# A change to a kernel

A Trainium2 kernel in raw Bass. Each change is traced through the code before it is run; then its result is given, and at the end why.

## The inputs

From the reference program:

~~~python
kernel_name = 'mk_perceiver_d2_seqx_r2_9aad09'
~~~

The reference program's inputs, by name, type and shape:

~~~text
x: float32 [16, 64, 512]
ctx_512: float32 [16, 1601, 256]
L0_xattn_Wq: float32 [512, 512]
L0_xattn_bq: float32 [512]
L0_xattn_Wk: float32 [256, 512]
L0_xattn_bk: float32 [512]
L0_xattn_Wv: float32 [256, 512]
L0_xattn_bv: float32 [512]
L0_xattn_Wo: float32 [512, 512]
L0_xattn_bo: float32 [512]
L0_attn_W_logA: float32 [16, 1, 32]
L0_attn_b_logA: float32 [16, 1]
L0_attn_W_XBC: float32 [16, 160, 32]
L0_attn_b_XBC: float32 [16, 160]
L0_attn_W_gate: float32 [16, 32, 32]
L0_attn_b_gate: float32 [16, 32]
L0_attn_W_out: float32 [512, 512]
L0_attn_b_out: float32 [512]
L0_ffn_router_w: float32 [16, 512]
L0_ffn_router_b: float32 [16]
L0_ffn_w1: float32 [2048, 512]
L0_ffn_b1: float32 [2048]
L0_ffn_w2: float32 [512, 2048]
L0_ffn_b2: float32 [512]
L1_xattn_Wq: float32 [512, 512]
L1_xattn_bq: float32 [512]
L1_xattn_Wk: float32 [256, 512]
L1_xattn_bk: float32 [512]
L1_xattn_Wv: float32 [256, 512]
L1_xattn_bv: float32 [512]
L1_attn_Wq: float32 [512, 64]
L1_attn_Wk: float32 [512, 64]
L1_attn_Wv: float32 [512, 512]
L1_ffn_w_gate: float32 [1536, 512]
L1_ffn_w_up: float32 [1536, 512]
L1_ffn_w_down: float32 [512, 1536]
~~~

## The kernel

This version passes the check below. Parts that the changes do not touch are left out, as marked.

~~~python
from contextlib import ExitStack
import numpy as np
import concourse.bass as bass
from concourse import mybir
F32 = mybir.dt.float32
BF16 = mybir.dt.bfloat16
ALU = mybir.AluOpType
ACT = mybir.ActivationFunctionType
AX = mybir.AxisListType.X
P = 128
B, L, D = 16, 64, 512
TOK = B * L
NT = TOK // P
KD = D // P
NK, CD = 1601, 256
KC = CD // P
H, DH = 16, D // 16
# ... lines 18 to 22 left out
QW = 401
QUARTERS = [(0, QW)] + [(QW + (QW - 1) * c, QW - 1) for c in range(3)]
NKP = 4 * QW
# ... lines 26 to 36 left out
QMAX = 32767.0
class Kit:
    def __init__(self, nc, d, out):
        self.nc, self.d, self.out = nc, d, out
        self.used = []
# ... lines 42 to 47 stand in the diff
    def sb(self, ctx, name, shape, dt=F32):
        return ctx.enter_context(self.nc.sbuf_tensor(name, shape, dt))
    def ps(self, ctx, name, shape, dt=F32):
        return ctx.enter_context(self.nc.psum_tensor(name, shape, dt))
    def sem(self, ctx, name):
        self.used.append(self.nc.alloc_semaphore(name=name))
        return self.used[-1]
    def tile_stats(self, dve, x, t, done):
        dve.wait_ge(*done)
# ... lines 57 to 65 left out
class Norm:
    def __init__(self, k, ctx, name, x, ident, banks, xT, loaded=None, xhat=None, split=None):
        self.split = split
        self.x, self.ident, self.banks, self.xT = x, ident, banks, xT
        self.loaded = loaded
        self.stats = k.sb(ctx, name + "_stats", [P, NT, 6]) if loaded else k.stats
        self.meanvar = k.sb(ctx, name + "_meanvar", [P, NT, 2])
        self.rstd = k.sb(ctx, name + "_rstd", [P, NT, 1])
        self.xhat = k.sb(ctx, name + "_xhat", [P, NT, D]) if xhat is None else xhat
        self.s_stats = k.sem(ctx, name + "_stats_done")
        self.small = k.sb(ctx, name + "_small", [P, 4, NT])
        self.s_var = k.sem(ctx, name + "_var_done")
        self.s_root = k.sem(ctx, name + "_root_done")
        self.s_hat = k.sem(ctx, name + "_xhat_done")
        self.s_low = k.sem(ctx, name + "_low_done")
        self.s_turned = k.sem(ctx, name + "_turned")
        self.s_xT = k.sem(ctx, name + "_xT_done")
    def on_vector(self, dve):
        before = NT if self.loaded else 0
# ... lines 85 to 93 left out
        dve.tensor_scalar(ve, self.meanvar[:, :, 1], EPS, None, ALU.add).then_inc(self.s_var, 1)
        dve.wait_ge(self.s_root, 1)
        dve.reciprocal(r, root).then_inc(self.s_var, 1)
        dve.wait_ge(self.s_var, 2)
        dve.tensor_tensor(u, r, r, ALU.mult).then_inc(self.s_var, 1)
        dve.wait_ge(self.s_var, 3)
        dve.tensor_tensor(u, u, ve, ALU.mult).then_inc(self.s_var, 1)
        dve.wait_ge(self.s_var, 4)
        dve.tensor_scalar(u, u, -0.5, 1.5, ALU.mult, ALU.add).then_inc(self.s_var, 1)
        dve.wait_ge(self.s_var, 5)
        dve.tensor_tensor(self.rstd[:, :, 0], r, u, ALU.mult).then_inc(self.s_var, 1)
        dve.wait_ge(self.s_var, 6)
        for t in range(NT):
            dve.tensor_scalar(self.xhat[:, t, :], self.x[:, t, :], self.meanvar[:, t, 0:1],
                              self.rstd[:, t, :], ALU.subtract, ALU.mult).then_inc(self.s_hat, 1)
    def on_tensor(self, pe):
        for t in range(NT):
            self.turn_on_tensor(pe, t)
    def turn_on_tensor(self, pe, t):
        pe.wait_ge(self.s_hat, t + 1)
        if t >= len(self.banks):
            pe.wait_ge(self.s_xT, t - len(self.banks) + 1)
        for j in range(KD):
            last = pe.transpose(self.banks[t % len(self.banks)][:, j * P:(j + 1) * P],
                                self.xhat[:, t, j * P:(j + 1) * P], self.ident[:])
        last.then_inc(self.s_turned, 1)
# ... lines 120 to 138 left out
def constants(k, ident, tri, low):
    nc = k.nc
    with ExitStack() as ctx:
        s_set = k.sem(ctx, "c_set")
# ... lines 143 to 145 left out
        def _(pool):
# ... lines 147 to 150 left out
            pool.affine_select(out=ident[:], in_=ident[:], compare_op=ALU.not_equal, fill=1.0, base=0,
                               pattern=[[-1, P]], channel_multiplier=1).then_inc(s_done, 1)
            pool.affine_select(out=tri[:], in_=tri[:], compare_op=ALU.is_ge, fill=0.0, base=0,
                               pattern=[[1, P]], channel_multiplier=-1).then_inc(s_done, 1)
            pool.wait_ge(s_done, 2)
            pool.affine_select(out=tri[:, L:P], in_=tri[:, L:P], compare_op=ALU.is_ge, fill=0.0, base=-L,
                               pattern=[[0, P - L]], channel_multiplier=1).then_inc(s_done, 1)
            pool.affine_select(out=low[:], in_=low[:], compare_op=ALU.is_ge, fill=FAR, base=0,
                               pattern=[[-1, P]], channel_multiplier=1).then_inc(s_done, 1)
            pool.wait_ge(s_done, 4)
            pool.affine_select(out=low[:, 0:L], in_=low[:, 0:L], compare_op=ALU.is_ge, fill=FAR, base=L - 1,
                               pattern=[[0, L]], channel_multiplier=-1).then_inc(s_done, 1)
            pool.wait_ge(s_done, 5)
def cross0_queries(k, ident, qT, wk, wv, bk):
    nc, d = k.nc, k.d
    with ExitStack() as ctx:
        x = k.sb(ctx, "q0_x", [P, NT, D])
        xT = k.sb(ctx, "q0_xT", [P, KD, TOK])
# ... lines 169 to 173 left out
        picks = k.sb(ctx, "q0_picks", [P, H, P], BF16)
        banks = [k.ps(ctx, f"q0_bank{n}", [P, 512]) for n in range(4)]
# ... lines 176 to 184 left out
        s_hi = k.sem(ctx, "q0_hi_done")
        s_lo = k.sem(ctx, "q0_lo_done")
        norm = Norm(k, ctx, "q0", x, ident, banks[0:2], xT,
                    lambda t: (s_x, 16) if t < NT // 2 else (s_x2, 16))
        block = ctx.enter_context(nc.Block())
        xv = d["x"].rearrange("(t p) n -> p t n", p=P)
        groups = [(m, c) for m in range(KD) for c in range(TOK // 512)]
# ... lines 192 to 205 left out
        def _(pool):
            pool.memset(picks[:], 0.0).then_inc(s_pick, 1)
            for n in range(3):
                pool.wait_ge(s_pick, n + 1)
                pool.affine_select(out=picks[:], in_=picks[:], compare_op=ALU.not_equal, fill=1.0, base=-32 * n,
                                   pattern=[[-1, H], [0, P]], channel_multiplier=1).then_inc(s_pick, 1)
        @block.vector
        def _(dve):
# ... lines 214 to 220 left out
            for n, (m, c) in enumerate(groups):
# ... lines 222 to 225 left out
                src = qf[:, n % 2, :].rearrange("p (b q) -> p b q", q=L)
# ... lines 227 to 245 left out
PROJ = []
# ... lines 247 to 254 left out
RING = 3
# ... lines 256 to 275 left out
def ring_events(b, p):
    g = RING_BASE[b] + sum(1 for s in PLANS[b][:p] for e in s if e[0] != "pv")
    groups = 0
# ... lines 279 to 287 left out
def cross0_batches(k, ident, qT, wk, wv, bk, catT, bvT, wo):
    nc, d = k.nc, k.d
    with ExitStack() as ctx:
        stage = k.sb(ctx, "x0_stage", [P, 2, KC, QW])
# ... lines 292 to 296 left out
        prob = k.sb(ctx, "x0_prob", [P, 2, NKP])
        pT = k.sb(ctx, "x0_pT", [P, 2, 2, NPT, P], BF16)
        spare = k.x[:].rearrange("p t n -> p (t n)")
# ... lines 300 to 304 left out
        zero = k.sb(ctx, "x0_zero", [P, KC])
# ... lines 306 to 432 left out
        def _(pe):
# ... lines 434 to 436 left out
            def project(n, b_next, g):
                kind, c, m = PROJ[n]
# ... lines 439 to 441 left out
                bank = ring[g % RING]
# ... lines 443 to 509 left out
        def _(act):
            def project_hi(n, par, g):
                kind, c, m = PROJ[n]
# ... lines 513 to 565 left out
        def _(dve):
# ... lines 567 to 570 left out
            def project_hi(n, par, g):
                kind, c, m = PROJ[n]
# ... lines 573 to 580 left out
            def project_lo(n, par, g):
                kind, c, m = PROJ[n]
# ... lines 583 to 608 left out
            for b, plan in enumerate(PLANS):
                for p in range(len(plan)):
# ... lines 611 to 615 left out
                    for e, g, vector in ring_events(b, p):
# ... lines 617 to 620 left out
                        elif e[0] == "out":
                            dve.wait_ge(ring_full, g + 1)
                            tok = slice(L * e[1], L * e[1] + L)
                            for n in range(4):
                                dve.tensor_scalar(catT[:, n // 2, n % 2, tok], ring[g % RING][:, L * n:L * n + L],
                                                  bvT[:, n:n + 1], None, ALU.add).then_inc((hi_done, s_cat, s_cat, ring_free)[n], 1)
                    if b < B:
                        inverse(pair)
def load_x_again(k, sp, x, s_in):
    sp.dma_start(x[:], k.d["x"].rearrange("(t p) n -> p t n", p=P)).then_inc(s_in, 16)
def cross0_output(k, x, catT, wo):
    nc, d = k.nc, k.d
    NB_O = 8
    with ExitStack() as ctx:
        bo = k.sb(ctx, "o0_bo", [P, D])
        banks = [k.ps(ctx, f"o0_bank{n}", [P, 512]) for n in range(8)]
        s_in = k.sem(ctx, "o0_in")
# ... lines 638 to 642 left out
        def _(sp):
            load_x_again(k, sp, x, s_in)
            sp.dma_start(bo[:], d["L0_xattn_bo"].partition_broadcast(P)).then_inc(s_in, 16)
            sp.wait_ge(s_in, 32)
# ... lines 647 to 656 left out
        def _(dve):
            dve.wait_ge(s_in, 32)
            for t in range(NT):
                dve.tensor_tensor(x[:, t, :], x[:, t, :], bo[:], ALU.add).then_inc(s_x, 1)
            for t in range(NT):
                dve.wait_ge(s_x, t + 1)
                dve.wait_ge(s_sum, t + 1)
                dve.tensor_tensor(x[:, t, :], x[:, t, :], banks[t % NB_O][:], ALU.add).then_inc(s_out, 1)
# ... lines 665 to 668 left out
def state_space(k, ident, tri, x):
    nc, d = k.nc, k.d
    with ExitStack() as ctx:
        xT = k.sb(ctx, "m_xT", [P, KD, TOK])
# ... lines 673 to 682 left out
        bO = k.sb(ctx, "m_bO", [P, D])
        part_rows = slice(0, 64 + H)
# ... lines 685 to 687 left out
        xn = k.sb(ctx, "m_xn", [P, NT, D])
        xb = k.sb(ctx, "m_xb", [P, 2, D])
# ... lines 690 to 696 left out
        rest = k.sb(ctx, "m_cum_rest", [P, TOK])
        middle = k.sb(ctx, "m_cum_middle", [P, TOK], BF16)
        decay = k.sb(ctx, "m_decay", [P, 2, 2, 4, P])
        dec = decay[:, 1]
# ... lines 701 to 706 stand in the diff
        s_b = k.sem(ctx, "m_b_in")
        s_p = k.sem(ctx, "m_p_full")
        s_pf = k.sem(ctx, "m_p_free")
        s_x = k.sem(ctx, "m_x_full")
# ... lines 711 to 713 left out
        s_gT = k.sem(ctx, "m_gT_done")
# ... lines 715 to 719 left out
        s_r = k.sem(ctx, "m_r_full")
# ... lines 721 to 725 left out
        s_xo = k.sem(ctx, "m_xo")
        s_out = k.sem(ctx, "m_out")
        norm = Norm(k, ctx, "m", x, ident, banks[0:2], xT)
# ... lines 729 to 732 left out
        GATE_FROM = len(steps) - 2 * KD
        def projected(t):
            return two[1 + t % 2][:].rearrange("p (b n) -> p b n", b=2)[:, :, 0:2 * XA].rearrange(
                "p b (g n) -> p b g n", g=2)
# ... lines 737 to 742 stand in the diff
            sp.dma_start(bX[:], d["L0_attn_bX"].partition_broadcast(P)).then_inc(s_w, 16)
            sp.dma_start(bA[:], d["L0_attn_bA"].partition_broadcast(P)).then_inc(s_w, 16)
            sp.dma_start(wB[:], d["L0_attn_WB"]).then_inc(s_w, 16)
            sp.dma_start(wC[:], d["L0_attn_WC"]).then_inc(s_w, 16)
# ... lines 747 to 749 left out
            sp.dma_start(bG[:], d["L0_attn_bG"]).then_inc(s_b, 16)
            sp.dma_start(bO[:], d["L0_attn_bO"].partition_broadcast(P)).then_inc(s_b, 16)
            sp.dma_start(sel3[:].rearrange("p h n -> p (h n)"), k.picks).then_inc(s_sel3, 16)
            sp.dma_start(wO[:], d["L0_attn_W_out"].rearrange("(g p) n -> p g n", p=P)).then_inc(s_b, 16)
# ... lines 754 to 759 stand in the diff
                pe.wait_ge(norm.s_xT, t + 1)
                if t >= 2:
                    pe.wait_ge(s_xb, t - 1)
                    pe.wait_ge(s_la, t - 1)
                for g in range(KD):
                    last = pe.matmul(banks[2 + 2 * (t % 2) + g // 2][:, XA * (g % 2):XA * (g % 2) + XA],
                                     xT[:, g, t * P:(t + 1) * P], wXA[:, g, :], start=True, stop=True)
                last.then_inc(s_x, 1)
            norm.turn_on_tensor(pe, 0)
            norm.turn_on_tensor(pe, 1)
            pe.wait_ge(s_w, 16 * 6)
            for t in range(NT):
                inputs(t)
                if t + 2 < NT:
                    norm.turn_on_tensor(pe, t + 2)
            def gate(n):
                if n >= 2:
                    pe.wait_ge(s_gT, n - 1)
                pe.matmul(banks[4 + n % 2], wG[:, n // 2, :], xT[:, n // 2, 512 * (n % 2):512 * (n % 2) + 512],
# ... lines 779 to 802 left out
            pe.wait_ge(s_gT, 2 * KD)
# ... lines 804 to 818 left out
            for n, (t, g) in enumerate(units):
# ... lines 820 to 828 left out
                last.then_inc(s_r, 1)
# ... lines 830 to 849 left out
        def _(act):
# ... lines 851 to 866 left out
            for n in range(len(units)):
                act.wait_ge(s_r, 2 * n + 1)
# ... lines 869 to 873 left out
        def _(dve):
            norm.on_vector(dve)
            dve.wait_ge(s_w, 16 * 6)
            for t in range(NT):
# ... lines 878 to 880 left out
                dve.tensor_tensor(xb[:, t % 2, :].rearrange("p (b g n) -> p b g n", b=2, g=2), projected(t)[:, :, :, 0:P],
                                  bX[:].rearrange("p (b g n) -> p b g n", b=2, g=2), ALU.add).then_inc(s_xb, 1)
                dve.tensor_tensor(la[:, t, :].rearrange("p (b g n) -> p b g n", b=2, g=2), projected(t)[:, :, :, P:XA],
                                  bA[:].rearrange("p (b g n) -> p b g n", b=2, g=2), ALU.add).then_inc(s_la, 1)
            dve.wait_ge(s_la, NT)
            dve.wait_ge(s_zero, 1)
# ... lines 887 to 889 left out
            dve.tensor_scalar(barred[:], tri[:].unsqueeze(1).broadcast_to([P, 4, P]), -BARRED, BARRED,
                              ALU.mult, ALU.add).then_inc(s_bar, 1)
            dve.wait_ge(s_c, 1)
            for n in range(2):
# ... lines 894 to 897 left out
                dve.tensor_tensor(rest[part_rows, c], sums, cum3[part_rows, c], ALU.subtract).then_inc(s_cumT, 1)
# ... lines 899 to 902 left out
                dve.tensor_tensor(cum3[low_, c], rest[low_, c], middle[low_, c], ALU.subtract).then_inc(s_cumT, 1)
                dve.wait_ge(s_cumT, 6 * n + 5)
                dve.tensor_scalar(minus3[part_rows, c], cum3[part_rows, c], -1.0, None, ALU.mult).then_inc(s_cumT, 1)
            dve.wait_ge(s_b, 16 * 5)
            for n in range(2 * KD):
                dve.wait_ge(s_g, n + 1)
                dve.tensor_scalar(gT[:, n // 2, 512 * (n % 2):512 * (n % 2) + 512], banks[4 + n % 2],
                                  bG[:, n // 2:n // 2 + 1], None, ALU.add).then_inc(s_gT, 1)
            for t in range(NT):
                dve.tensor_tensor(x[:, t, :], x[:, t, :], bO[:], ALU.add).then_inc(s_xo, 1)
            def gated(n):
                t, g = units[n]
                dve.wait_ge(s_y, n + 1)
                dve.tensor_tensor(yg[:, g, t * P:(t + 1) * P], banks[6 + n % 2][:, 0:P],
                                  gT[:, g, t * P:(t + 1) * P], ALU.mult).then_inc(s_yg, 1)
            def mixed(n):
                dve.wait_ge(s_dec, n + 1)
                dve.wait_ge(s_r, 2 * (n + 1))
                if n >= 2:
                    dve.wait_ge(s_y, n - 1)
                for r in range(2):
                    last = dve.tensor_tensor(mix[:, n % 2, r::2, :], dec[:, n % 2, r::2, :],
                                             banks[2 + 2 * (n % 2) + r][:, 0:2 * P].rearrange("p (a i) -> p a i", a=2),
                                             ALU.mult)
                last.then_inc(s_mix, 1)
            for n, (t, g) in enumerate(units):
# ... lines 929 to 931 left out
            for n in range(len(units) - 3, len(units)):
                gated(n)
            for t in range(NT):
                dve.wait_ge(s_xo, NT)
# ... lines 936 to 978 stand in the diff
        b1 = k.sb(ctx, "f_b1", [P, NB])
        b2 = k.sb(ctx, "f_b2", [P, D])
# ... lines 981 to 1008 stand in the diff
        s_masked = k.sem(ctx, "f_masked_done")
        s_hhi = k.sem(ctx, "f_h_hi_done")
        s_hlo = k.sem(ctx, "f_h_lo_done")
        s_y = k.sem(ctx, "f_y_full")
        s_xo = k.sem(ctx, "f_x_bias")
# ... lines 1014 to 1039 stand in the diff
                                   h[:, 0, blk, 512 * c:512 * c + 512], ALU.subtract).then_inc(s_hlo, 1)
                for i in dq.fronts(n):
                    dq.multiply_on_gpsimd(pool, i)
            for i in range(dq.EARLY, dq.count):
# ... lines 1044 to 1064 stand in the diff
            def masks(n):
                blk, c = groups[n]
                if n >= 2:
# ... lines 1068 to 1093 stand in the diff
                    pe.wait_ge(s_out, t - 1)
                for i, (hh, hw) in enumerate(TERMS):
                    for j in range(NB):
                        last = pe.matmul(banks[t % 2][:], h[:, hh, j, t * P:(t + 1) * P], w2[:, hw, j, :],
                                         start=(i == 0 and j == 0), stop=(i == 2 and j == NB - 1))
                    if i == 2:
                        last.then_inc(s_y, 1)
                    for p in dq.turns(len(groups) + 3 * t + i):
                        dq.turn_on_tensor(pe, p)
        @block.scalar
        def _(act):
            def high(n):
                blk, c = groups[n]
# ... lines 1107 to 1117 stand in the diff
                    act.wait_ge(s_masked, n - 1)
                nc.scalar.activation(act_out[:, n % 2, :], banks[3 + n % 3][:], ACT.Relu,
                                     bias=b1[:, blk:blk + 1]).then_inc(s_relu, 1)
                if n >= 1:
                    high(n - 1)
                for i in dq.turns(n - 1):
                    dq.high_on_scalar(act, i)
            high(len(groups) - 1)
            for i in range(dq.count):
                if dq.turn_at(i) >= len(groups) - 1:
                    dq.high_on_scalar(act, i)
        @block.vector
# ... lines 1130 to 1180 stand in the diff
                    dq.front_on_vector(dve, i)
            dve.wait_ge(s_xo, NT)
            for t in range(NT):
                for slot in range(len(groups) + 3 * t, len(groups) + 3 * t + 3):
                    for i in dq.turns(slot - 1):
                        dq.low_on_vector(dve, i)
                    for i in dq.fronts(slot):
                        dq.front_on_vector(dve, i)
                dve.wait_ge(s_y, t + 1)
                dve.tensor_tensor(x[:, t, :], x[:, t, :], banks[t % 2][:], ALU.add).then_inc(s_out, 1)
                k.tile_stats(dve, x, t, (s_out, t + 1))
            for i in dq.turns(len(groups) + 3 * NT - 1):
                dq.low_on_vector(dve, i)
# ... lines 1194 to 1204 left out
def cross1_queries(k, ident, x, qk, cq, cT, cT_in, cn, cn_in):
    nc, d = k.nc, k.d
    with ExitStack() as ctx:
        xT = k.sb(ctx, "yq_xT", [P, KD, TOK])
# ... lines 1209 to 1214 left out
        banks = [k.ps(ctx, f"yq_bank{n}", [P, 512]) for n in range(8)]
        wide = [banks[n] for n in (2, 3, 5)]
        s_in = k.sem(ctx, "yq_in")
# ... lines 1218 to 1223 left out
        norm = Norm(k, ctx, "yq", x, ident, banks[0:2], xT)
        block = ctx.enter_context(nc.Block())
        groups = [(m, c) for c in range(2) for m in range(KD)]
        kgroups = [(m, c) for c in range(2) for m in range(KC)]
        @block.sync
        def _(sp):
            sp.dma_start(wq[:], d["L1_xattn_Wq"].rearrange("(j p) n -> p j n", p=P)).then_inc(s_in, 16)
            sp.dma_start(wkT[:], d["L1_xattn_WkT"].rearrange("(j p) n -> p j n", p=P)).then_inc(s_in, 16)
            sp.dma_start(bq[:], d["L1_xattn_bq"]).then_inc(s_in, 16)
            sp.dma_start(bk[:], d["L1_xattn_bk"]).then_inc(s_in, 16)
            sp.dma_start(bv[:], d["L1_xattn_bv"].partition_broadcast(P)).then_inc(s_in, 16)
# ... lines 1235 to 1241 left out
            sp.wait_ge(s_in, 80)
        @block.tensor
        def _(pe):
            norm.on_tensor(pe)
            pe.wait_ge(s_in, 80)
# ... lines 1247 to 1287 left out
def cross1_batches(k, ident, x, qk, cq, cT, cT_in, cn, cn_in):
    nc, d = k.nc, k.d
    with ExitStack() as ctx:
        qs = k.sb(ctx, "y_qs", [P, 2, KC, P])
        cqs = k.sb(ctx, "y_cqs", [P, 2])
        prob = k.sb(ctx, "y_prob", [P, 2, NK])
# ... lines 1294 to 1297 left out
        stat = k.sb(ctx, "y_stat", [P, 2, 4])
# ... lines 1299 to 1308 left out
        s_e = k.sem(ctx, "y_exp_done")
# ... lines 1310 to 1320 left out
        def _(sp):
            def load(u, par, ready):
# ... lines 1323 to 1327 left out
                for s in () if one else range(2):
                    src = ctxT[:, bass.ds(2 * u + s, 1)].rearrange("p a j n -> p (a j) n")
# ... lines 1330 to 1334 left out
                for s in () if one else range(2):
                    src = ctxN[:, bass.ds(2 * u + s, 1)].rearrange("p a n -> p (a n)")
# ... lines 1337 to 1465 left out
def self1(k, ident, low, x, wug, wd, w_in):
    nc, d = k.nc, k.d
    with ExitStack() as ctx:
        xT = k.sb(ctx, "s_xT", [P, KD, TOK])
# ... lines 1470 to 1472 left out
        v = k.sb(ctx, "s_v", [P, NT, D])
        sc = k.sb(ctx, "s_sc", [P, NT, P])
        prob = k.sb(ctx, "s_prob", [P, NT, P])
        pT = k.sb(ctx, "s_pT", [P, NT, P])
        stat = k.sb(ctx, "s_stat", [P, 4, NT])
        banks = [k.ps(ctx, f"s_bank{n}", [P, 512]) for n in range(8)]
        s_in = k.sem(ctx, "s_in")
        s_q = k.sem(ctx, "s_q_full")
        s_qc = k.sem(ctx, "s_q_done")
        s_v = k.sem(ctx, "s_v_full")
# ... lines 1483 to 1487 left out
        s_e = k.sem(ctx, "s_exp_done")
        s_t = k.sem(ctx, "s_turned")
        s_tc = k.sem(ctx, "s_turned_done")
        s_r = k.sem(ctx, "s_inv_done")
        s_o = k.sem(ctx, "s_o_full")
        s_x = k.sem(ctx, "s_x_done")
        norm = Norm(k, ctx, "sn", x, ident, banks[0:2], xT)
# ... lines 1495 to 1505 left out
        def _(pe):
# ... lines 1507 to 1514 left out
            def values(t):
# ... lines 1516 to 1520 left out
                last.then_inc(s_v, 1)
# ... lines 1522 to 1533 left out
            for t in range(NT):
                pe.wait_ge(s_e, t + 1)
# ... lines 1536 to 1544 left out
        def _(act):
            norm.on_scalar(nc, act)
            for t in range(NT):
                act.wait_ge(s_v, t + 1)
                nc.scalar.copy(v[:, t, :], banks[t % 2][:]).then_inc(s_vc, 1)
            act.wait_ge(s_b, 1)
            for t in range(NT):
                nc.scalar.activation(prob[:, t, :], sc[:, t, :], ACT.Exp, bias=stat[:, 1, t:t + 1],
                                     scale=float(DQ) ** -0.5, accum_out=stat[:, 2, t:t + 1]).then_inc(s_e, 1)
        @block.vector
        def _(dve):
# ... lines 1556 to 1560 left out
            for t in range(NT):
                dve.tensor_tensor(sc[:, t, :], banks[6 + t // 4][:, P * (t % 4):P * (t % 4) + P], low[:],
                                  ALU.add).then_inc(s_sc, 1)
            dve.wait_ge(s_sc, NT)
            dve.tensor_reduce(stat[:, 0, :], sc[:], AX, ALU.max).then_inc(s_m, 1)
            dve.wait_ge(s_m, 1)
            dve.tensor_scalar(stat[:, 1, :], stat[:, 0, :], -float(DQ) ** -0.5, None, ALU.mult).then_inc(s_b, 1)
# ... lines 1568 to 1571 left out
            dve.wait_ge(s_e, NT)
            dve.reciprocal(stat[:, 3, :], stat[:, 2, :]).then_inc(s_r, 1)
            dve.wait_ge(s_r, 1)
            for t in range(NT):
                dve.wait_ge(s_o, t + 1)
                dve.scalar_tensor_tensor(x[:, t, :], banks[2 + t % 4][:], stat[:, 3, t:t + 1], x[:, t, :],
                                         ALU.mult, ALU.add).then_inc(s_x, 1)
                k.tile_stats(dve, x, t, (s_x, t + 1))
NF = 1536
MF = NF // P
QB = 32
WCOLS = NF * D // P
# ... lines 1584 to 1593 stand in the diff
        self.s_in = [k.sem(ctx, f"w_in{n}") for n in range(self.SLOTS)]
        self.s_unit = k.sem(ctx, "w_units")
        self.s_back = k.sem(ctx, "w_scaled")
        self.s_turn = k.sem(ctx, "w_turned")
        self.s_hi = k.sem(ctx, "w_high")
        self.s_lo = k.sem(ctx, "w_low")
        self.s_out = [k.sem(ctx, f"w_out{n}") for n in range(self.PARTS)]
        self.pieces = []
        for n, name in enumerate(self.MATRICES):
            src = k.d[name].rearrange("(o p) c -> p o c", p=P)
            for a in range(MF):
                j, og = (a // (MF // 4), a % (MF // 4)) if n < 2 else (a, 0)
                c0 = (j * NF if n < 2 else 512 * j) + 512 * og
                self.pieces.append((src[:, 4 * og:4 * og + 4, P * j:P * j + P], k.scratch[name][:, :, c0:c0 + 512]))
        self.count = len(self.pieces)
    def front_at(self, i):
        return self.FIRST + 2 * i if i < self.EARLY else 32 + i - self.EARLY
    def turn_at(self, i):
        return min(self.front_at(i) + 4, 33) if i < self.EARLY else self.front_at(i) + 1
# ... lines 1613 to 1615 left out
        return [i for i in range(self.count) if self.turn_at(i) == slot]
    def on_sync(self, sp):
        def load(i):
            if i >= self.SLOTS:
# ... lines 1620 to 1626 stand in the diff
            if i + self.SLOTS < self.count:
                load(i + self.SLOTS)
            sp.wait_ge(self.s_lo, i + 1)
            sp.dma_start(self.pieces[i][1], self.parts[:, i % self.PARTS]).then_inc(self.s_out[i % self.PARTS], 16)
        for n in range(self.PARTS):
            sp.wait_ge(self.s_out[n], 16 * (self.count // self.PARTS))
    def front_on_vector(self, dve, i):
# ... lines 1634 to 1636 left out
        dve.wait_ge(self.s_in[i % self.SLOTS], 16 * (i // self.SLOTS + 1))
        if i >= self.SLOTS:
            dve.wait_ge(self.s_back, i - self.SLOTS + 1)
        dve.tensor_reduce(s, blocks, AX, ALU.max, apply_absolute_value=True).then_inc(self.s_unit, 1)
        dve.wait_ge(self.s_unit, 6 * i + 1)
        dve.tensor_scalar(s, s, 1.0 / 7.0, 1e-12, ALU.mult, ALU.max).then_inc(self.s_unit, 1)
        dve.wait_ge(self.s_unit, 6 * i + 2)
        dve.reciprocal(inv, s).then_inc(self.s_unit, 1)
        dve.wait_ge(self.s_unit, 6 * i + 3)
        dve.tensor_tensor(blocks, blocks, inv.unsqueeze(2).broadcast_to([P, 512 // QB, QB]),
                          ALU.mult).then_inc(self.s_unit, 1)
        dve.wait_ge(self.s_unit, 6 * i + 4)
        dve.tensor_scalar(w, w, ROUND, None, ALU.add).then_inc(self.s_unit, 1)
        dve.wait_ge(self.s_unit, 6 * i + 5)
        dve.tensor_scalar(w, w, ROUND, 7.0, ALU.subtract, ALU.min).then_inc(self.s_unit, 1)
    def multiply_on_gpsimd(self, pool, i):
        blocks = self.w[:, i % self.SLOTS, :].rearrange("p (b n) -> p b n", n=QB)
        pool.wait_ge(self.s_unit, 6 * i + 6)
        pool.tensor_tensor(blocks, blocks, self.scale[:, i % self.SLOTS, 0].unsqueeze(2).broadcast_to([P, 512 // QB, QB]),
                           ALU.mult).then_inc(self.s_back, 1)
    def turn_on_tensor(self, pe, i):
        pe.wait_ge(self.s_back, i + 1)
        if i:
            pe.wait_ge(self.s_lo, i)
        for a in range(4):
            last = pe.transpose(self.bank[:, P * a:P * a + P], self.w[:, i % self.SLOTS, P * a:P * a + P], self.ident[:])
        last.then_inc(self.s_turn, 1)
    def high_on_scalar(self, act, i):
        act.wait_ge(self.s_turn, i + 1)
        if i >= self.PARTS:
            act.wait_ge(self.s_out[i % self.PARTS], 16 * (i // self.PARTS))
        self.nc.scalar.copy(self.parts[:, i % self.PARTS, 0, :], self.bank[:]).then_inc(self.s_hi, 1)
    def low_on_vector(self, dve, i):
        dve.wait_ge(self.s_hi, i + 1)
        dve.tensor_tensor(self.parts[:, i % self.PARTS, 1, :], self.bank[:], self.parts[:, i % self.PARTS, 0, :],
                          ALU.subtract).then_inc(self.s_lo, 1)
def quant_ffn(k, ident, x, wug, wd, s_w):
    nc, d = k.nc, k.d
    with ExitStack() as ctx:
# ... lines 1676 to 1689 left out
        banks = [k.ps(ctx, f"g_bank{n}", [P, 512]) for n in range(8)]
# ... lines 1691 to 1720 left out
        norm = Norm(k, ctx, "g", x, ident, banks, None, xhat=xhat)
        block = ctx.enter_context(nc.Block())
        groups = [(1, m + a, c) for m in range(0, MF, 2) for c in range(2) for a in range(2)]
# ... lines 1724 to 1784 left out
        def _(act):
# ... lines 1786 to 1793 left out
            def hidden(n):
                w, m, c = groups[n]
                act.wait_ge(s_ug, n + 1)
                nc.scalar.mul((up, gate)[w][:, m, 512 * c:512 * c + 512], banks[2 + n % NB_G][:],
                              unit[:, 0, 0:1]).then_inc(s_ugc, 1)
# ... lines 1799 to 1961 left out
        ident = k.sb(ctx, "ident", [P, P])
# ... lines 1963 to 2006 left out
    ctx = i["ctx_512"]
# ... lines 2008 to 2050 left out
~~~

## The check

Each version is built for the chip and then run in the instruction-level simulator with its race detector on. The run must end, and the outputs must be finite and agree with the reference within bounds. A version can fail by a data race, a semaphore race, a deadlock, NaN or inf, wrong values, a read of memory that it has not written, or a refusal by the build. The simulator fills memory that was never written with NaN and refuses most reads of bytes that still belong to an earlier tile. The race detector takes semaphore waits and drains, with what follows from them, as order. Queue order serves between TensorE's matmuls and transposes, except in the row-tile case below; on another engine it does not order a compute instruction's write after an earlier compute instruction's read, whatever the distance. It also counts as data races, when nothing orders them, two engines on one PSUM bank and 32-partition quadrant, reads included; two matmuls from different row tiles of one tiling mode into one bank and quadrant; and two Pool instructions in which different Q7 cores both read or both write the same 16 partitions, the cores being counted from each operand's start partition. A wait on an engine's compute instruction covers its earlier compute instructions. Most reads of SBUF or PSUM bytes last written under another tensor's name are refused, padding included.

## Change 1, to the kernel above

~~~diff
--- before.py
+++ after.py
@@ -42,6 +42,8 @@
         self.stats = None
         self.x = None
         self.picks = nc.dram_tensor("head_picks", (P, H * P), BF16, kind="Internal").ap()
+        self.w1 = nc.dram_tensor("ffn_w1_parts", (4, P, 2, KD, 512), BF16, kind="Internal").ap()
+        self.w2 = nc.dram_tensor("ffn_w2_parts", (P, 2, NB, D), BF16, kind="Internal").ap()
         self.queries = nc.dram_tensor("q_rows", (B, P // 4, 4 * 2 * KD * L), BF16, kind="Internal").ap()
         self.scratch = {n: nc.dram_tensor(f"parts_{n}", (P, 2, WCOLS), BF16, kind="Internal").ap()
                         for n in Dequant.MATRICES}
@@ -701,6 +703,14 @@
         mix = k.sb(ctx, "m_mix", [P, 2, 4, P])
         two = [k.ps(ctx, f"m_banks{n}", [P, 1024]) for n in range(4)]
         banks = [two[n // 2][:, 512 * (n % 2):512 * (n % 2) + 512] for n in range(8)]
+        spare = xT[:].rearrange("p j n -> p (j n)")
+        fw = spare[:, 0:2048].rearrange("p (u n) -> p u n", u=2)
+        fw_parts = spare[:, 2048:4096].bitcast(BF16).rearrange("p (u h n) -> p u h n", u=2, h=2)
+        zero = k.sb(ctx, "m_zero_col", [P, 1])
+        s_fw = [k.sem(ctx, f"m_fw_in{n}") for n in range(2)]
+        s_fhi = k.sem(ctx, "m_fw_high")
+        s_flo = k.sem(ctx, "m_fw_low")
+        s_fout = [k.sem(ctx, f"m_fw_out{n}") for n in range(2)]
         s_zero = k.sem(ctx, "m_zero")
         s_sel3 = k.sem(ctx, "m_sel3_in")
         s_w = k.sem(ctx, "m_w_in")
@@ -737,6 +747,17 @@
         @block.gpsimd
         def _(pool):
             pool.memset(la3[:], 0.0).then_inc(s_zero, 1)
+            pool.memset(zero[:], 0.0).then_inc(s_zero, 1)
+            pool.wait_ge(s_zero, 2)
+            pool.wait_ge(s_xo, NT)
+            for i in range(16):
+                u = i % 2
+                pool.wait_ge(s_fw[u], 16 * (i // 2 + 1))
+                if i >= 2:
+                    pool.wait_ge(s_fout[u], 32 * (i // 2))
+                pool.tensor_tensor(fw_parts[:, u, 0], fw[:, u], zero[:].broadcast_to([P, 1024]), ALU.add).then_inc(s_fhi, 1)
+                pool.wait_ge(s_fhi, i + 1)
+                pool.tensor_tensor(fw_parts[:, u, 1], fw[:, u], fw_parts[:, u, 0], ALU.subtract).then_inc(s_flo, 1)
         @block.sync
         def _(sp):
             sp.dma_start(wXA[:], d["L0_attn_WXA"]).then_inc(s_w, 16)
@@ -754,6 +775,31 @@
             sp.wait_ge(s_w, 16 * 6)
             sp.wait_ge(s_b, 16 * 5)
             sp.wait_ge(s_sel3, 16)
+            def load_part(i):
+                if i >= 2:
+                    sp.wait_ge(s_flo, i - 1)
+                if i < 8:
+                    src = d["L0_ffn_w1"].rearrange("(j p) n -> p j n", p=P)[:, i // 2, 1024 * (i % 2):1024 * (i % 2) + 1024]
+                    sp.dma_start(fw[:, i % 2], src).then_inc(s_fw[i % 2], 16)
+                else:
+                    src = d["L0_ffn_w2"].rearrange("(j p) n -> p j n", p=P)[:, 2 * (i - 8):2 * (i - 8) + 2, :]
+                    sp.dma_start(fw[:, i % 2].rearrange("p (j n) -> p j n", j=2), src).then_inc(s_fw[i % 2], 16)
+            sp.wait_ge(s_gT, 2 * KD)
+            load_part(0)
+            load_part(1)
+            for i in range(16):
+                for h, done in ((0, s_fhi), (1, s_flo)):
+                    sp.wait_ge(done, i + 1)
+                    src = fw_parts[:, i % 2, h].rearrange("p (q n) -> p q n", q=2)
+                    if i < 8:
+                        to = k.w1[2 * (i % 2):2 * (i % 2) + 2, :, h, i // 2, :].rearrange("q p n -> p q n")
+                    else:
+                        to = k.w2[:, h, 2 * (i - 8):2 * (i - 8) + 2, :]
+                    sp.dma_start(to, src).then_inc(s_fout[i % 2], 16)
+                if i + 2 < 16:
+                    load_part(i + 2)
+            for u in range(2):
+                sp.wait_ge(s_fout[u], 32 * 8)
         @block.tensor
         def _(pe):
             def inputs(t):
@@ -936,43 +982,18 @@
                 dve.wait_ge(s_o, t + 1)
                 dve.tensor_tensor(x[:, t, :], x[:, t, :], banks[6 + t % 2][:], ALU.add).then_inc(s_out, 1)
                 k.tile_stats(dve, x, t, (s_out, t + 1))
-class Split:
-    WIDTH = 2048
-    def __init__(self, k, ctx, name, pieces):
-        self.nc, self.pieces = k.nc, pieces
-        self.stage = k.sb(ctx, name + "_stage", [P, 2, self.WIDTH])
-        self.s_in = [k.sem(ctx, f"{name}_in{n}") for n in range(2)]
-        self.s_hi = k.sem(ctx, name + "_hi_done")
-        self.s_lo = k.sem(ctx, name + "_lo_done")
-    def view(self, n):
-        a, b = self.pieces[n][0].shape[1:]
-        return self.stage[:, n % 2, 0:a * b].rearrange("p (a b) -> p a b", a=a)
-    def on_sync(self, sp):
-        for n, (src, _, _) in enumerate(self.pieces):
-            if n >= 2:
-                sp.wait_ge(self.s_lo, n - 1)
-            sp.dma_start(self.view(n), src).then_inc(self.s_in[n % 2], 16)
-    def high_on_scalar(self, act, which):
-        for n in which:
-            act.wait_ge(self.s_in[n % 2], 16 * (n // 2 + 1))
-            self.nc.scalar.copy(self.pieces[n][1], self.view(n)).then_inc(self.s_hi, 1)
-    def low_on_gpsimd(self, pool):
-        for n, (_, hi, lo) in enumerate(self.pieces):
-            pool.wait_ge(self.s_hi, n + 1)
-            pool.tensor_tensor(lo, self.view(n), hi, ALU.subtract).then_inc(self.s_lo, 1)
 TERMS = ((0, 0), (1, 0), (0, 1))
 NB, BW = 16, 128
 TOPK = NB // 4
 def block_ffn(k, ident, x):
     nc, d = k.nc, k.d
-    F = NB * BW
     with ExitStack() as ctx:
         h = k.sb(ctx, "f_h", [P, 2, NB, TOK], BF16)
         early = h[:, 0].rearrange("p a n -> p (a n)").bitcast(F32)
         xhat = early[:, 0:NT * D].rearrange("p (t n) -> p t n", t=NT)
         xT = early[:, NT * D:2 * NT * D].rearrange("p (j n) -> p j n", j=KD)
         xs = k.sb(ctx, "f_x_split", [P, 2, KD, TOK], BF16)
-        w1 = k.sb(ctx, "f_w1", [P, 2, KD, F], BF16)
+        w1 = k.sb(ctx, "f_w1", [P, 4, 2, KD, 512], BF16)
         w2 = k.sb(ctx, "f_w2", [P, 2, NB, D], BF16)
         rw = k.sb(ctx, "f_router", [P, KD, NB])
         rb = k.sb(ctx, "f_router_b", [P, NB])
@@ -981,28 +1002,29 @@
         logit = k.sb(ctx, "f_logit", [P, NT, NB])
         stat = k.sb(ctx, "f_stat", [P, 3, NT])
         prob = k.sb(ctx, "f_prob", [P, NT, NB])
-        beats = k.sb(ctx, "f_beats", [P, 2, NB, NB])
+        beats = h[:, 1].rearrange("p a n -> p (a n)").bitcast(F32)[:, 0:2 * 4 * NB * NB].rearrange(
+            "p (u t i j) -> p u t i j", u=2, t=4, i=NB)
+        order = k.sb(ctx, "f_order", [P, 1, NB])
         lower = k.sb(ctx, "f_lower", [P, NB, NB])
-        rank = k.sb(ctx, "f_rank", [P, NT, NB])
+        rank = k.sb(ctx, "f_rank", [P, 3, NT, NB])
         mask = k.sb(ctx, "f_mask", [P, NT, NB])
         maskT = k.sb(ctx, "f_maskT", [NB, TOK], BF16)
         sel = k.sb(ctx, "f_sel", [NB, NB, P], BF16)
         act_out = k.sb(ctx, "f_relu", [P, 2, 512])
         masked = k.sb(ctx, "f_masked", [P, 2, 512])
         banks = [k.ps(ctx, f"f_bank{n}", [P, 512]) for n in range(8)]
-        pieces = [(d["L0_ffn_w1"].rearrange("(j p) n -> p j n", p=P)[:, j:j + 1, :], w1[:, 0, j:j + 1, :],
-                   w1[:, 1, j:j + 1, :]) for j in range(KD)]
-        pieces += [(d["L0_ffn_w2"].rearrange("(j p) n -> p j n", p=P)[:, j:j + 4, :], w2[:, 0, j:j + 4, :],
-                    w2[:, 1, j:j + 4, :]) for j in range(0, NB, 4)]
-        split = Split(k, ctx, "f_split", pieces)
-        dq = Dequant(k, ctx, split.stage, (split.s_lo, len(pieces)), banks[2], ident)
+        dq = Dequant(k, ctx, k.sb(ctx, "f_stage", [P, 2, 2048]), banks[2], ident)
+        w1_in = [k.sem(ctx, f"f_w1_in{n}") for n in range(4)]
+        w2_in = k.sem(ctx, "f_w2_in")
         s_in = k.sem(ctx, "f_in")
         s_set = k.sem(ctx, "f_set")
-        s_sel = k.sem(ctx, "f_sel_done")
+        s_low = k.sem(ctx, "f_lower_set")
         s_r = k.sem(ctx, "f_router_full")
-        s_v = k.sem(ctx, "f_route_step")
+        s_v = [k.sem(ctx, f"f_route_step{c}") for c in range(2)]
         s_e = k.sem(ctx, "f_exp_done")
-        s_mt = k.sem(ctx, "f_maskT_full")
+        s_order = k.sem(ctx, "f_order_set")
+        s_mtt = k.sem(ctx, "f_maskT_full")
+        s_mt = k.sem(ctx, "f_mask_rows_full")
         s_mtc = k.sem(ctx, "f_maskT_done")
         s_h = k.sem(ctx, "f_h_full")
         s_relu = k.sem(ctx, "f_relu_done")
@@ -1014,26 +1036,27 @@
         s_out = k.sem(ctx, "f_out")
         norm = Norm(k, ctx, "f", x, ident, banks[0:2], xT, xhat=xhat, split=(xs[:, 0], xs[:, 1]))
         block = ctx.enter_context(nc.Block())
-        groups = [(blk, c) for blk in range(NB) for c in range(2)]
+        groups = [(blk, c) for c in range(2) for blk in range(NB)]
+        SECOND = 10
         @block.sync
         def _(sp):
             sp.dma_start(rw[:], d["L0_ffn_router_w"].rearrange("(j p) n -> p j n", p=P)).then_inc(s_in, 16)
             sp.dma_start(rb[:], d["L0_ffn_router_b"].partition_broadcast(P)).then_inc(s_in, 16)
             sp.dma_start(b1[:], d["L0_ffn_b1"]).then_inc(s_in, 16)
             sp.dma_start(b2[:], d["L0_ffn_b2"].partition_broadcast(P)).then_inc(s_in, 16)
-            split.on_sync(sp)
+            sp.dma_start(sel[:].rearrange("p h n -> p (h n)"), k.picks[0:NB]).then_inc(s_in, 16)
+            for q in range(4):
+                sp.dma_start(w1[:, q].rearrange("p h j n -> p (h j n)"),
+                             k.w1[q].rearrange("p h j n -> p (h j n)")).then_inc(w1_in[q], 16)
+            sp.dma_start(w2[:].rearrange("p h j n -> p (h j n)"), k.w2.rearrange("p h j n -> p (h j n)")).then_inc(w2_in, 16)
             dq.on_sync(sp)
-            sp.wait_ge(s_in, 64)
+            sp.wait_ge(s_in, 80)
         @block.gpsimd
         def _(pool):
-            pool.memset(sel[:], 0.0).then_inc(s_set, 1)
             pool.memset(lower[:], 1.0).then_inc(s_set, 1)
-            pool.wait_ge(s_set, 2)
-            pool.affine_select(out=sel[:], in_=sel[:], compare_op=ALU.not_equal, fill=1.0, base=0,
-                               pattern=[[-1, NB], [0, P]], channel_multiplier=1).then_inc(s_sel, 1)
+            pool.wait_ge(s_set, 1)
             pool.affine_select(out=lower[:], in_=lower[:], compare_op=ALU.is_ge, fill=0.0, base=-1,
-                               pattern=[[1, NB], [-1, NB]], channel_multiplier=0).then_inc(s_sel, 1)
-            split.low_on_gpsimd(pool)
+                               pattern=[[1, NB], [-1, NB]], channel_multiplier=0).then_inc(s_low, 1)
             for n, (blk, c) in enumerate(groups):
                 pool.wait_ge(s_hhi, n + 1)
                 pool.tensor_tensor(h[:, 1, blk, 512 * c:512 * c + 512], masked[:, n % 2, :],
@@ -1044,21 +1067,31 @@
                 dq.multiply_on_gpsimd(pool, i)
         @block.tensor
         def _(pe):
-            norm.on_tensor(pe)
-            pe.wait_ge(s_in, 64)
-            for t in range(NT):
+            def routed(t):
                 pe.wait_ge(norm.s_xT, t + 1)
                 for j in range(KD):
-                    last = pe.matmul(banks[2][:, NB * t:NB * t + NB], xT[:, j, t * P:(t + 1) * P], rw[:, j, :],
+                    last = pe.matmul(banks[2 + 4 * (t // 4)][:, NB * (t % 4):NB * (t % 4) + NB], xT[:, j, t * P:(t + 1) * P], rw[:, j, :],
                                      start=(j == 0), stop=(j == KD - 1))
-            last.then_inc(s_r, 1)
+                if t % 4 == 3:
+                    last.then_inc(s_r, 1)
+            norm.turn_on_tensor(pe, 0)
+            norm.turn_on_tensor(pe, 1)
+            pe.wait_ge(s_in, 80)
+            for t in range(NT):
+                if t + 2 < NT:
+                    norm.turn_on_tensor(pe, t + 2)
+                routed(t)
             def hidden(n):
                 blk, c = groups[n]
+                if c == 0 and blk % 4 == 0:
+                    pe.wait_ge(w1_in[blk // 4], 16)
+                if blk == 0:
+                    pe.wait_ge(norm.s_low, 4 * c + 4)
                 if n >= 3:
                     pe.wait_ge(s_relu, n - 2)
                 for i, (hw, hx) in enumerate(TERMS):
                     for j in range(KD):
-                        last = pe.matmul(banks[3 + n % 3][:], w1[:, hw, j, blk * BW:(blk + 1) * BW],
+                        last = pe.matmul(banks[3 + n % 3][:], w1[:, blk // 4, hw, j, blk % 4 * BW:blk % 4 * BW + BW],
                                          xs[:, hx, j, 512 * c:512 * c + 512],
                                          start=(i == 0 and j == 0), stop=(i == 2 and j == KD - 1))
                 last.then_inc(s_h, 1)
@@ -1068,26 +1101,29 @@
                     pe.wait_ge(s_masked, n - 1)
                 pe.matmul(banks[6 + n % 2][:], sel[:, blk, :], maskT[:, 512 * c:512 * c + 512],
                           start=True, stop=True).then_inc(s_mt, 1)
-            pe.wait_ge(split.s_lo, KD)
-            pe.wait_ge(norm.s_low, NT)
-            for n in range(3):
-                hidden(n)
-            pe.wait_ge(s_v, 6 + 6 * NT)
-            for t in range(NT):
-                last = pe.transpose(banks[t // 4][0:NB, P * (t % 4):P * (t % 4) + P], mask[:, t, :], ident[:])
-            last.then_inc(s_mt, 1)
-            pe.wait_ge(s_sel, 2)
-            pe.wait_ge(s_mtc, 2)
-            for n in range(3):
-                if n < 2:
-                    masks(n)
+            def turned_masks(c):
+                pe.wait_ge(s_v[c], 12)
+                for t in range(4):
+                    last = pe.transpose(banks[c][0:NB, P * t:P * t + P], mask[:, 4 * c + t, :], ident[:])
+                last.then_inc(s_mtt, 1)
+            hidden(0)
+            hidden(1)
+            turned_masks(0)
+            hidden(2)
+            pe.wait_ge(s_mtc, 1)
+            masks(0)
+            masks(1)
             for n in range(3, len(groups)):
+                if n == SECOND:
+                    turned_masks(1)
+                if n == NB + 1:
+                    pe.wait_ge(s_mtc, 2)
                 masks(n - 1)
                 hidden(n)
                 for i in dq.turns(n):
                     dq.turn_on_tensor(pe, i)
             masks(len(groups) - 1)
-            pe.wait_ge(split.s_lo, KD + 4)
+            pe.wait_ge(w2_in, 16)
             pe.wait_ge(s_hlo, len(groups))
             for t in range(NT):
                 if t >= 2:
@@ -1107,11 +1143,10 @@
                 act.wait_ge(s_masked, n + 1)
                 nc.scalar.copy(h[:, 0, blk, 512 * c:512 * c + 512], masked[:, n % 2, :]).then_inc(s_hhi, 1)
             norm.on_scalar(nc, act)
-            split.high_on_scalar(act, range(0, 2))
-            act.wait_ge(s_v, 3)
-            nc.scalar.activation(prob[:], logit[:], ACT.Exp).then_inc(s_e, 1)
-            split.high_on_scalar(act, range(2, KD + 4))
-            act.wait_ge(s_in, 64)
+            for c in range(2):
+                act.wait_ge(s_v[c], 3)
+                nc.scalar.activation(prob[:, 4 * c:4 * c + 4, :], logit[:, 4 * c:4 * c + 4, :], ACT.Exp).then_inc(s_e, 1)
+            act.wait_ge(s_in, 80)
             for n, (blk, c) in enumerate(groups):
                 act.wait_ge(s_h, n + 1)
                 if n >= 2:
@@ -1130,51 +1165,84 @@
         def _(dve):
             norm.on_vector(dve)
             norm.low_on_vector(dve)
-            dve.wait_ge(s_in, 64)
-            dve.wait_ge(s_r, 1)
-            dve.tensor_tensor(logit[:], banks[2][:, 0:NT * NB].rearrange("p (t n) -> p t n", t=NT),
-                              rb[:].unsqueeze(1).broadcast_to([P, NT, NB]), ALU.add).then_inc(s_v, 1)
-            dve.wait_ge(s_v, 1)
-            dve.tensor_reduce(stat[:, 0, :], logit[:], AX, ALU.max).then_inc(s_v, 1)
-            dve.wait_ge(s_v, 2)
-            dve.tensor_tensor(logit[:], logit[:], stat[:, 0, :].unsqueeze(2).broadcast_to([P, NT, NB]),
-                              ALU.subtract).then_inc(s_v, 1)
-            dve.wait_ge(s_e, 1)
-            dve.tensor_reduce(stat[:, 1, :], prob[:], AX, ALU.add).then_inc(s_v, 1)
-            dve.wait_ge(s_v, 4)
-            dve.reciprocal(stat[:, 2, :], stat[:, 1, :]).then_inc(s_v, 1)
-            dve.wait_ge(s_v, 5)
-            dve.tensor_tensor(prob[:], prob[:], stat[:, 2, :].unsqueeze(2).broadcast_to([P, NT, NB]),
-                              ALU.mult).then_inc(s_v, 1)
-            dve.wait_ge(s_v, 6)
-            dve.wait_ge(s_sel, 2)
-            for t in range(NT):
-                pj = prob[:, t, :].unsqueeze(1).broadcast_to([P, NB, NB])
-                pi = prob[:, t, :].unsqueeze(2).broadcast_to([P, NB, NB])
-                if t:
-                    dve.wait_ge(s_v, 6 + 6 * t)
-                dve.tensor_tensor(beats[:, 0], pj, pi, ALU.is_gt).then_inc(s_v, 1)
-                dve.tensor_tensor(beats[:, 1], pj, pi, ALU.is_equal).then_inc(s_v, 1)
-                dve.wait_ge(s_v, 6 + 6 * t + 2)
-                dve.tensor_tensor(beats[:, 1], beats[:, 1], lower[:], ALU.mult).then_inc(s_v, 1)
-                dve.wait_ge(s_v, 6 + 6 * t + 3)
-                dve.tensor_tensor(beats[:, 0], beats[:, 0], beats[:, 1], ALU.add).then_inc(s_v, 1)
-                dve.wait_ge(s_v, 6 + 6 * t + 4)
-                dve.tensor_reduce(rank[:, t, :], beats[:, 0], AX, ALU.add).then_inc(s_v, 1)
-                dve.wait_ge(s_v, 6 + 6 * t + 5)
-                dve.tensor_scalar(mask[:, t, :], rank[:, t, :], float(TOPK), None, ALU.is_lt).then_inc(s_v, 1)
-            dve.wait_ge(s_mt, 1)
-            for n in range(2):
-                dve.tensor_copy(maskT[:, 512 * n:512 * n + 512], banks[n][0:NB, :]).then_inc(s_mtc, 1)
-            for t in range(NT):
-                dve.tensor_tensor(x[:, t, :], x[:, t, :], b2[:], ALU.add).then_inc(s_xo, 1)
+            dve.wait_ge(s_in, 80)
+            dve.wait_ge(s_low, 1)
+            dve.tensor_reduce(order[:, 0, :], lower[:], AX, ALU.add).then_inc(s_order, 1)
+            def tiles(c):
+                return slice(4 * c, 4 * c + 4)
+            def wide(a):
+                return a.unsqueeze(2).broadcast_to([P, 4, NB])
+            def softmax(c):
+                dve.wait_ge(s_r, c + 1)
+                z, p, s = logit[:, tiles(c), :], prob[:, tiles(c), :], stat[:, :, tiles(c)]
+                dve.tensor_tensor(z, banks[2 + 4 * c][:, 0:4 * NB].rearrange("p (t n) -> p t n", t=4),
+                                  rb[:].unsqueeze(1).broadcast_to([P, 4, NB]), ALU.add).then_inc(s_v[c], 1)
+                dve.wait_ge(s_v[c], 1)
+                dve.tensor_reduce(s[:, 0], z, AX, ALU.max).then_inc(s_v[c], 1)
+                dve.wait_ge(s_v[c], 2)
+                dve.tensor_tensor(z, z, wide(s[:, 0]), ALU.subtract).then_inc(s_v[c], 1)
+                dve.wait_ge(s_e, c + 1)
+                dve.tensor_reduce(s[:, 1], p, AX, ALU.add).then_inc(s_v[c], 1)
+                dve.wait_ge(s_v[c], 4)
+                dve.reciprocal(s[:, 2], s[:, 1]).then_inc(s_v[c], 1)
+                dve.wait_ge(s_v[c], 5)
+                dve.tensor_tensor(p, p, wide(s[:, 2]), ALU.mult).then_inc(s_v[c], 1)
+            def compared(c):
+                p = prob[:, tiles(c), :]
+                dve.wait_ge(s_v[c], 6)
+                dve.tensor_tensor(beats[:, 0], p.unsqueeze(2).broadcast_to([P, 4, NB, NB]),
+                                  p.unsqueeze(3).broadcast_to([P, 4, NB, NB]), ALU.is_ge).then_inc(s_v[c], 1)
+            def below(c):
+                dve.wait_ge(s_v[c], 7)
+                dve.tensor_tensor(beats[:, 1], beats[:, 0], lower[:].unsqueeze(1).broadcast_to([P, 4, NB, NB]),
+                                  ALU.mult).then_inc(s_v[c], 1)
+            def beaten(c):
+                dve.wait_ge(s_v[c], 8)
+                dve.tensor_reduce(rank[:, 0, tiles(c), :], beats[:, 1], AX, ALU.add).then_inc(s_v[c], 1)
+            def beating(c):
+                dve.wait_ge(s_v[c], 8)
+                dve.tensor_reduce(rank[:, 1, tiles(c), :], beats[:, 1].rearrange("p t i j -> p t j i"), AX,
+                                  ALU.add).then_inc(s_v[c], 1)
+            def masked_of(c):
+                dve.wait_ge(s_v[c], 10)
+                dve.tensor_tensor(rank[:, 2, tiles(c), :], rank[:, 0, tiles(c), :], rank[:, 1, tiles(c), :],
+                                  ALU.subtract).then_inc(s_v[c], 1)
+                dve.wait_ge(s_v[c], 11)
+                dve.wait_ge(s_order, 1)
+                dve.scalar_tensor_tensor(mask[:, tiles(c), :], rank[:, 2, tiles(c), :], float(NB - 1 - TOPK),
+                                         order[:].broadcast_to([P, 4, NB]), ALU.add, ALU.is_lt).then_inc(s_v[c], 1)
+            def turned_mask(c):
+                dve.wait_ge(s_mtt, c + 1)
+                dve.tensor_copy(maskT[:, 512 * c:512 * c + 512], banks[c][0:NB, :]).then_inc(s_mtc, 1)
+            softmax(0)
+            compared(0)
+            below(0)
+            beaten(0)
+            beating(0)
+            masked_of(0)
+            softmax(1)
+            turned_mask(0)
             for n, (blk, c) in enumerate(groups):
                 dve.wait_ge(s_relu, n + 1)
-                dve.wait_ge(s_mt, n + 2)
+                dve.wait_ge(s_mt, n + 1)
                 if n >= 2:
                     dve.wait_ge(s_hlo, n - 1)
                 dve.tensor_tensor(masked[:, n % 2, :], act_out[:, n % 2, :], banks[6 + n % 2][:],
                                   ALU.mult).then_inc(s_masked, 1)
+                if n == 0:
+                    compared(1)
+                elif n == 1:
+                    below(1)
+                elif n == 2:
+                    beaten(1)
+                elif n == 3:
+                    beating(1)
+                elif n == 4:
+                    masked_of(1)
+                elif n == SECOND:
+                    turned_mask(1)
+                elif n >= NB and n - NB < NT:
+                    dve.tensor_tensor(x[:, n - NB, :], x[:, n - NB, :], b2[:], ALU.add).then_inc(s_xo, 1)
                 for i in dq.turns(n - 1):
                     dq.low_on_vector(dve, i)
                 for i in dq.fronts(n):
@@ -1584,10 +1652,10 @@
 class Dequant:
     MATRICES = ("L1_ffn_w_up", "L1_ffn_w_gate", "L1_ffn_w_down")
     SLOTS, PARTS = 4, 3
-    EARLY = 14
-    FIRST = 4
-    def __init__(self, k, ctx, stage, free, bank, ident):
-        self.k, self.nc, self.bank, self.ident, self.free = k, k.nc, bank, ident, free
+    EARLY = 13
+    FIRST = 6
+    def __init__(self, k, ctx, stage, bank, ident):
+        self.k, self.nc, self.bank, self.ident = k, k.nc, bank, ident
         self.w = stage[:].rearrange("p a n -> p (a n)").rearrange("p (s n) -> p s n", n=512)
         self.scale = k.sb(ctx, "w_scale", [P, self.SLOTS, 2, 512 // QB])
         self.parts = k.sb(ctx, "w_parts", [P, self.PARTS, 2, 512], BF16)
@@ -1620,7 +1688,6 @@
                 sp.wait_ge(self.s_turn, i - self.SLOTS + 1)
             sp.dma_start(self.w[:, i % self.SLOTS, :].rearrange("p (o c) -> p o c", o=4),
                          self.pieces[i][0]).then_inc(self.s_in[i % self.SLOTS], 16)
-        sp.wait_ge(*self.free)
         for i in range(self.SLOTS):
             load(i)
         for i in range(self.count):
~~~

### Trace

1. The hunks, in order.
- Kit: DRAM tensors `w1` (4,P,2,KD,512) and `w2` (P,2,NB,D).
- state_space tensors: `fw` and `fw_parts` over `xT`; `m_zero_col`; semaphores `s_fw`, `s_fhi`, `s_flo`, `s_fout`.
- state_space pool: a second memset on `s_zero`, then 16 hi/lo splits.
- state_space sync: `load_part`, and stores to `k.w1` and `k.w2`.
- `Split` is removed. block_ffn: `w1` becomes [P,4,2,KD,512], `beats` moves into `h[:, 1]`, `rank` grows to three planes, `order` is new, and `s_v` becomes two semaphores.
- block_ffn sync: `sel` comes from `k.picks`, and `w1` and `w2` come from DRAM. `groups` becomes c-major.
- Tensor: router halves use banks 2 and 6; the mask transposes are split per half.
- Scalar: exp per half. Vector: routing per half, with the second half interleaved into the group loop.
- Dequant: `EARLY` 13, `FIRST` 6, no `free` wait.

2. Does the staging in `xT` overwrite live data? `xT` holds 4096 fp32 per partition. `fw` takes 0:2048 and `fw_parts` takes 2048:4096, which is 4096 bf16 = 2*2*1024. Loads start after `sp.wait_ge(s_gT, 2 * KD)`, which follows the last gate matmul. The steps before the gates and the storage of `yg` are left out. Nothing printed reads `xT` later.

3. Are the staging slots safe? For i=2, `load_part` waits `s_flo` >= 1, so both pool reads of slot 0 are done. Pool then waits `s_fw[0]` >= 32 and `s_fout[0]` >= 32, which is both stores of i=0. For i=15 it waits `s_fw[1]` >= 128 and `s_fout[1]` >= 224. The end waits 32*8 = 256 = 8 pieces * 2 stores * 16. Waits for full totals meet the rule, in the Trainium skill's DMA page, that partial counts say nothing of what has landed.

4. Can `dve.wait_ge(s_zero, 1)` be met by the wrong memset? Both increments come from Pool, with the `la3` memset first, and a wait on an engine's compute instruction covers its earlier compute instructions. Pool itself waits for 2 before reading `zero`. No fault here.

5. Layout. Piece i=3 has j=1 and columns 1024:2048; it goes to quarters 2 and 3 at `h, 1`. The reader takes `w1[:, blk // 4, hw, j, blk % 4 * BW ...]`, which agrees. For i=8, `w2` rows 0:2 are [P,2,512] on both sides. `k.picks[0:NB]` is [16,2048]; rows 0..15 hold 1 where p equals h, so it replaces the old `sel`.

6. Ranking arithmetic. `lower[i,j]` is 1 for j<i. Plane 0 gives A_i, the earlier j with p_j >= p_i. Plane 1, summed over i, gives the later entries that do not beat entry j, B_j. The rank is A + (15 - i) - B, and rank < 4 is A - B + 11 < i, with `order` = i and NB-1-TOPK = 11. The values are right provided `beats` stays intact.

7. PSUM and progress. `softmax(1)` reads bank 6 before `turned_mask(0)`, whose `s_mtc` gates `masks(0)` into bank 6. At n=10 PE waits `s_v[1]` >= 12, which DVE reaches after n=4; that needs `s_mt` >= 5, and masks 0..8 are already issued by then. `masks(16)` at n=17 waits `s_mtc` >= 2, set by DVE after `masked(10)`. No cycle appears.

8. Where does `beats` lie? `h[:, 1]` is 16 blocks of 1024 bf16, 2048 bytes each. `beats` is 2*4*256 fp32: `beats[:, 0]` is bytes 0..4095, blocks 0 and 1; `beats[:, 1]` is bytes 4096..8191, blocks 2 and 3. The first half runs before any group. The second half runs inside the group loop, where Pool writes the low parts into the same bytes.

9. Is that overlap ordered? Group 0 is (blk 0, c 0). DVE issues `masked(0)` with `s_masked`, then `compared(1)`, which writes `beats[:, 0]`, bytes 0..4095. Scalar waits `s_masked` >= 1 and copies with `s_hhi`. Pool waits only `pool.wait_ge(s_hhi, n + 1)` and writes `h[:, 1, 0, 0:512]`, bytes 0..1023.
Pool's write therefore follows `masked(0)`, but nothing places it before or after `compared(1)`. DVE's first `s_hlo` wait is at n=2, after `compared(1)`, and Pool waits on nothing that `compared(1)` raises. The two writes to bytes 0..1023 are unordered.

10. The later trips. At n=1 Pool writes block 1, bytes 2048..3071, while `below(1)` reads `beats[:, 0]`; Pool's `s_hhi` >= 2 follows only `masked(1)`. At n=2 Pool writes block 2, bytes 4096..5119, while `beaten(1)` reads `beats[:, 1]`. At n=3 block 3 meets `beating(1)` in the same way. Could a hidden wait close this? The pool loop is printed in full from its `s_hhi` wait to the `dq` calls, and no such wait is in it.

11. Consequences. If Pool lands first, `compared(1)` replaces the low part of block 0; if DVE lands first, the comparisons of the second half are damaged. Either way values would also suffer, but the unordered pair exists on every schedule.

12. Remaining places. `SECOND`, `w1_in`, `w2_in` and the `x` bias at n=16..23 (`s_xo` reaches 8) count correctly. The new operands are SBUF on Pool and at most one PSUM tensor on DVE. Space shrinks: the old `beats` tensor leaves and `rank` grows by 1 KiB. No refusal is visible.

13. Weighing: the certain fault is the sharing of `h[:, 1]` blocks 0..3 between the second half's `beats` on DVE and the low parts on Pool. The race detector should report it, and wrong values would come only behind it. The forecast is a data race.

Verdict before the run: it fails with a data race (chance of passing: 4 in 100).

### Result

The version failed with a data race.

~~~text
RaceCondition: Single-core race (core 0)
WRITE(f_h) without proper synchronization with prior op WRITE(f_h) which is DVE instruction #1228, but this WRITE is only synchronized with DVE instructions through #1227.
Prior Instruction I-21644 : DVE TensorTensor wait:S[f_route_step1]>=6 out=[dt.float32@f_h_set+8192:[[16384, 128], [1, 1024]]] in=[dt.float32@f_prob_set+64:[[128, 128], [16, 4], [0, 16], [1, 16]], dt.float32@f_prob_set+64:[[128, 128], [1, 64], [0, 16]]] op=AluOpType.is_ge  update:S[f_route_step1]++1
Current Instruction I-19931 :  PL TensorTensor wait:S[f_h_hi_done]>=1 out=[dt.bfloat16@f_h_set+16384:[[32768, 128], [1, 512]]] in=[dt.float32@f_masked_set:[[1024, 128], [1, 512]], dt.bfloat16@f_h_set:[[32768, 128], [1, 512]]] op=AluOpType.subtract  update:S[f_h_lo_done]++1
  Fil
~~~

## Trying a fix

Step 9 found it: DVE #1228, `compared(1)` waiting `f_route_step1` >= 6, writes `f_h_set+8192` in fp32; Pool's low part waiting `f_h_hi_done` >= 1 writes the same byte 16384 and is ordered only through #1227. Moving `beats` to blocks 12..15 also closes step 10's pairs.

~~~diff
--- before.py
+++ after.py
@@ -1003,5 +1003,5 @@
         stat = k.sb(ctx, "f_stat", [P, 3, NT])
         prob = k.sb(ctx, "f_prob", [P, NT, NB])
-        beats = h[:, 1].rearrange("p a n -> p (a n)").bitcast(F32)[:, 0:2 * 4 * NB * NB].rearrange(
+        beats = h[:, 1].rearrange("p a n -> p (a n)").bitcast(F32)[:, NB * TOK // 2 - 2 * 4 * NB * NB:NB * TOK // 2].rearrange(
             "p (u t i j) -> p u t i j", u=2, t=4, i=NB)
         order = k.sb(ctx, "f_order", [P, 1, NB])
~~~

`beats` now takes fp32 elements 6144..8191, blocks 12..15. Pool first writes there at n=12, after `s_hhi` >= 13, hence after `masked(12)` on DVE. That follows `masked_of(1)` at n=4, whose wait for 10 covers the last readers. Space and counts stay as they were. The remaining risk is a later fault that the first race hid, perhaps in the shifted `Dequant` slots, whose recount shows no cycle. Chance of passing: 88 in 100.

The patched version passed the check.

The run confirms that the moved view passes the simulator; the patched version was not run on a chip. The patch cures the fault, adds no wait and gives up nothing of the change. A separate tensor for `beats` would also do if space allows. The try's cause says "the same byte 16384": 16384 is Pool's offset in bf16 elements, and both writes start at byte 32768 of `f_h`.

## Why change 1 failed

The check takes waits, with what follows from them, as order: a wait on an engine's compute instruction covers its earlier compute instructions, never those issued after it. Before the change `beats` was its own tensor, `f_beats`, so no wait was needed against Pool.

A chip can be harmed: engines run in parallel, and the Trainium skill's overview calls unsynchronised access to one memory a real hazard. The low parts or the second half's comparisons could be overwritten.

The trace in hindsight. The forecast was right, and by the reported cause. Steps 8 and 9 decided it: the byte ranges within `h[:, 1]`, and a wait that reaches back only to `masked(0)`. Step 11 overstates the damage: if Pool's write to block 0 lands after `below(1)` has read `beats[:, 0]`, neither the low part nor the comparisons suffer from that pair, so wrong values are possible but not certain. Step 2 rested partly on left-out lines about later reads of `xT`. The pairs in step 10 are not named by the message; they follow from the same lines, and the patched version moves all of them away. Its pass also settles, for the simulator, the doubts about deadlock, staging slots and ranking values in steps 2 to 7.

To carry over. When scratch is moved into a buffer that a later loop fills, and part of the scratch work is interleaved into that loop, check for each trip which bytes the other engine writes, and whether waits order that write before or after every scratch access to those bytes. A wait on an earlier instruction of the scratch engine does not cover a scratch instruction issued after it.
